# A change to a kernel

A Trainium2 kernel in raw Bass. Each change is traced through the code before it is run; then its result is given, and at the end why.

## The inputs

From the reference program:

~~~python
kernel_name = 'mk_seq_preln_d2_jaxref_r8_9247a7'
~~~

The reference program's inputs, by name, type and shape:

~~~text
L0_attn_x: float32 [16, 512, 128]
L0_attn_Wq: float32 [128, 128]
L0_attn_bq: float32 [128]
L0_attn_Wk: float32 [128, 128]
L0_attn_bk: float32 [128]
L0_attn_Wv: float32 [128, 128]
L0_attn_bv: float32 [128]
L0_attn_Wo: float32 [128, 128]
L0_attn_bo: float32 [128]
L0_ffn_rw1: float32 [128, 512]
L0_ffn_rb1: float32 [512]
L0_ffn_rw2: float32 [512, 8]
L0_ffn_rb2: float32 [8]
L0_ffn_W1: float32 [8, 128, 512]
L0_ffn_b1: float32 [8, 512]
L0_ffn_W2: float32 [8, 512, 128]
L0_ffn_b2: float32 [8, 128]
L1_attn_w_qkv: float32 [128, 3072]
L1_attn_w_out: float32 [1024, 128]
L1_attn_b_out: float32 [128]
L1_attn_logit_scale: float32 [16, 1, 1]
L1_ffn_phi_w: float32 [2048, 128]
L1_ffn_phi_b: float32 [2048]
L1_ffn_expert_w: float32 [64, 128, 128]
L1_ffn_expert_b: float32 [64, 128]
~~~

## The kernel

This version passes the check below. Parts that the changes do not touch are left out, as marked.

~~~python
import math
from contextlib import ExitStack
import concourse.bass as bass
from concourse import mybir
ALU = mybir.AluOpType
ACT = mybir.ActivationFunctionType
AX = mybir.AxisListType
F32 = mybir.dt.float32
BF16 = mybir.dt.bfloat16
F16 = mybir.dt.float16
F32R = mybir.dt.float32r
P = 128
D = 128
BATCHES = 16
SEQ = 512
TILES = SEQ // P
HEADS = 16
LN_EPS = 1e-5
HD = D // HEADS
PARTS_Q = (0, 0, 0, 1, 1, 2)
PARTS_K = (0, 1, 2, 0, 1, 0)
ROW_ALIBI = len(PARTS_Q) * HD
ROW_MAX = ROW_ALIBI + 3
ROWS = ROW_MAX + 2
ST_AT = {0: 0, 1: 512, 3: 896, 2: 1024}
ST_COLS = 1280
VW = HD + 1
GROUP = 4
GROUPS = HEADS // GROUP
GW = P // GROUP
REPLICAS = len(PARTS_Q) + len(PARTS_K)
WEIGHT_LOADS = 11 + 1 + 4
MAX_HEADS = range(3, 12)
MAX_UNITS = [(qt, h, max(1, 4 // (qt + 1))) for qt in range(TILES) for h in range(0, HEADS, max(1, 4 // (qt + 1)))]
def order_of_work(after, front, back, first):
    units = iter(range(len(MAX_UNITS)))
    spread = sum(len(steps_of_head(h)) for h in MAX_HEADS)
    steps, taken = 0, 0
    work = []
    for h in range(HEADS):
        between = []
        if h == 0 and back:
            between.append(("values", 0))
        if h == 1 and back and not first:
            between.append(("turn_out", 0))
        if h == 2 and back and not first:
            between.append(("project", 0))
        if h == 12 and front:
            between.append(("turn_shifts", 0))
        if h == 13 and after:
            between.append(("turn_rows", 0))
        if h == 14 and after:
            between.append(("queries_keys", 0))
        for n, step in enumerate(steps_of_head(h)):
            if back:
                work.append(step)
            if n == 0:
                work += between
            if front and h in MAX_HEADS:
                steps += 1
                upto = steps * len(MAX_UNITS) // spread
                work += [("max", next(units)) for _ in range(upto - taken)]
                taken = upto
        if back and h % GROUP == 2 and h > GROUP:
            work.append(("turn", h // GROUP - 1))
        if h == MAX_HEADS[-1]:
            work += [("shifts", 0)] * front + [("rows", 0)] * after
    if back:
        work += [("attend", (GROUPS - 1, kt)) for kt in range(TILES)] + [("turn", GROUPS - 1)]
    return work
def steps_of_head(h):
    attends = [("attend", (h // GROUP - 1, kt)) for kt in range(TILES)] if h % GROUP == 0 and h else []
    return [("scores", h), *attends[:2], ("second_scores", h), *attends[2:], ("last_scores", h)]
def above_zero(eng, sem, value):
    if not isinstance(value, int) or value > 0:
        eng.wait_ge(sem, value)
class Memory:
    def __init__(self, nc, ctx):
        self.nc, self.ctx, self.sems = nc, ctx, []
        ctx.callback(self.give_back_semaphores)
    def sb(self, name, shape, dt=F32):
        return self.ctx.enter_context(self.nc.sbuf_tensor(name, shape, dt))
    def ps(self, name, shape, dt=F32):
        return self.ctx.enter_context(self.nc.psum_tensor(name, shape, dt))
    def sem(self, name):
        self.sems.append(self.nc.alloc_semaphore(name))
        return self.sems[-1]
    def give_back_semaphores(self):
        if self.sems:
            self.nc.clear_and_free_semaphores(self.sems)
            self.nc.all_engine_barrier()
class LayerNorm:
    def __init__(self, mem, tag, tiles=TILES):
        self.tiles = tiles
        self.stats = mem.sb(f"{tag}_stats", [P, tiles, 6])
        self.mv = mem.sb(f"{tag}_mv", [P, tiles, 2])
        self.rstd = mem.sb(f"{tag}_rstd", [P, tiles])
        self.stats_ready = mem.sem(f"{tag}_stats_ready")
        self.mv_ready = mem.sem(f"{tag}_mv_ready")
        self.var = mem.sb(f"{tag}_var", [P, tiles])
        self.power = mem.sb(f"{tag}_power", [P, tiles])
        self.eps = mem.sb(f"{tag}_eps", [P, tiles])
        self.carrier = mem.sb(f"{tag}_carrier", [P, 1])
        self.power_ready = mem.sem(f"{tag}_power_ready")
        self.var_ready = mem.sem(f"{tag}_var_ready")
        self.rstd_ready = mem.sem(f"{tag}_rstd_ready")
        self.ready = mem.sem(f"{tag}_ready")
    def set_up(self, nc, pool):
        nc.gpsimd.memset(self.power[:, :], -0.5).then_inc(self.power_ready, 1)
        nc.gpsimd.memset(self.eps[:, :], LN_EPS).then_inc(self.power_ready, 1)
        pool.wait_ge(self.power_ready, 2)
    def take_rstd(self, nc, pool, b):
        pool.wait_ge(self.mv_ready, b + 1)
        nc.gpsimd.tensor_tensor(self.var[:, :], self.mv[:, :, 1], self.eps[:, :], ALU.add).then_inc(self.var_ready, 1)
        pool.wait_ge(self.var_ready, b + 1)
        nc.gpsimd.tensor_tensor(self.rstd[:, :], self.var[:, :], self.power[:, :], ALU.pow).then_inc(self.rstd_ready, 1)
    def run(self, nc, dve, rows, out, b):
        self.take_statistics(nc, dve, rows, b)
        self.normalise(nc, dve, rows, out, b)
    def take_statistics(self, nc, dve, rows, b):
        for t in range(self.tiles):
            last = nc.vector.bn_stats(self.stats[:, t, :], rows(t))
        last.then_inc(self.stats_ready, 1)
        dve.wait_ge(self.stats_ready, b + 1)
        nc.vector.tensor_copy(self.carrier[:, :], self.stats[:, 0, 0:1])
        for t in range(self.tiles):
            last = nc.vector.bn_aggr(self.mv[:, t, :], self.stats[:, t, :])
        last.then_inc(self.mv_ready, 1)
    def normalise(self, nc, dve, rows, out, b):
        dve.wait_ge(self.rstd_ready, b + 1)
        for t in range(self.tiles):
            last = nc.vector.tensor_scalar(out[:, t, :], rows(t), self.mv[:, t, 0:1], self.rstd[:, t:t + 1],
                                           ALU.subtract, ALU.mult)
        last.then_inc(self.ready, 1)
def stage_causal_attention(nc, X, ident, x_in, w, c):
    with ExitStack() as ctx:
        mem = Memory(nc, ctx)
        sb, ps, sem = mem.sb, mem.ps, mem.sem
        wq, wk, wo = (sb(n, [D, D]) for n in ("a_wq", "a_wk", "a_wo"))
        wv = sb("a_wv", [D, HEADS * VW])
        bq, bk = sb("a_bq", [P, 1]), sb("a_bk", [P, 1])
        bv = sb("a_bv", [P, HEADS * VW])
        bo = sb("a_bo", [1, D])
        ones = sb("a_ones", [1, P])
        identb = sb("a_identb", [P, P], BF16)
        mask_qk = sb("a_mask_qk", [P, P], BF16)
        mask_kq = sb("a_mask_kq", [P, P], BF16)
        xn = sb("a_xn", [P, TILES, D])
        xnT = [sb(f"a_xnT{i}", [D, SEQ]) for i in range(2)]
        full = [sb(f"a_full_{n}", [P, SEQ]) for n in "qk"]
        rest = [sb(f"a_rest_{n}", [P, SEQ]) for n in "qk"]
        parts = [sb(f"a_parts_{n}", [P, 3, SEQ], BF16) for n in "qk"]
        heads_q = [sb(f"a_heads_q{i}", [ROWS, HEADS, SEQ], BF16) for i in range(2)]
        heads_k = [sb(f"a_heads_k{i}", [ROWS, HEADS, SEQ], BF16) for i in range(2)]
        parts_dram = nc.dram_tensor("a_parts_dram", [2, P, 3, SEQ], BF16).ap()
        v = sb("a_v", [P, TILES, HEADS * GW])
        neg_max = sb("a_neg_max", [P, TILES, HEADS])
        max_parts = sb("a_max_parts", [P, TILES, 2, HEADS], BF16)
        maxT = sb("a_maxT", [2 * HEADS, SEQ], BF16)
        probs = [sb(f"a_probs{i}", [P, GROUP, ST_COLS]) for i in range(2)]
        group_out = [sb(f"a_group_out{i}", [P, SEQ]) for i in range(2)]
        rsum = sb("a_rsum", [P, TILES, GROUP])
        heads_out = sb("a_heads_out", [P, TILES, D])
        outT = sb("a_outT", [D, SEQ])
        ps_st = ps("a_ps_st", [P, 3 * 512])
        ps_max = ps("a_ps_max", [P, 2, 512])
        ps_out = ps("a_ps_out", [P, 2, 512])
        ps_misc = ps("a_ps_misc", [P, 512])
        ln = LayerNorm(mem, "a_ln")
        x0_loaded, x_loaded, w_loaded = sem("a_x0_loaded"), sem("a_x_loaded"), sem("a_w_loaded")
        ones_ready = sem("a_ones_ready")
        xnT_made, xnT_ready = sem("a_xnT_made"), sem("a_xnT_ready")
        q_made, k_made = sem("a_q_made"), sem("a_k_made")
        made = [q_made, k_made]
        full_ready = [sem(f"a_full_{n}_ready") for n in "qk"]
        hi_ready = [sem(f"a_hi_{n}_ready") for n in "qk"]
        rest_ready = [sem(f"a_rest_{n}_ready") for n in "qk"]
        mid_ready = [sem(f"a_mid_{n}_ready") for n in "qk"]
        lo_ready = [sem(f"a_lo_{n}_ready") for n in "qk"]
        parts_stored = sem("a_parts_stored")
        heads_loaded = [sem(f"a_heads_loaded{i}") for i in range(2)]
        max_made, max_taken = sem("a_max_made"), sem("a_max_taken")
        max_hi_ready, max_parts_ready = sem("a_max_hi_ready"), sem("a_max_parts_ready")
        maxT_made, maxT_ready = sem("a_maxT_made"), sem("a_maxT_ready")
        max_rows_loaded = [sem(f"a_max_rows_loaded{i}") for i in range(2)]
        v_made, v_ready = sem("a_v_made"), sem("a_v_ready")
        st_a_made, st_b_made = sem("a_st_a_made"), sem("a_st_b_made")
        exp_a_done, exp_b_done = sem("a_exp_a_done"), sem("a_exp_b_done")
        av_done = sem("a_av_done")
        v_zeroed = sem("a_v_zeroed")
        group_out_ready, group_turned = sem("a_group_out_ready"), sem("a_group_turned")
        rsum_ready, heads_out_ready = sem("a_rsum_ready"), sem("a_heads_out_ready")
        outT_made, outT_ready = sem("a_outT_made"), sem("a_outT_ready")
        proj_made, x_added = sem("a_proj_made"), sem("a_x_added")
        loads = [(wq, w["wqT"]), (wk, w["wkT"]), (wo, w["woT"]), (wv, w["wvT"]), (bq, w["bq"]), (bk, w["bk"]),
                 (bo, w["bo"]), (identb, c["ident_bf16"]), (mask_qk, c["mask_qk"]), (mask_kq, c["mask_kq"]),
                 (ident, c["ident"])]
        x_view = x_in.rearrange("b (t p) d -> p (b t) d", p=P)
        with nc.Block() as block:
            def pipeline(eng, step):
                step(0, None, None, 1, 0, None, None)
                step(1, 0, None, 0, 0, 0, None)
                step(2, 1, 0, 1, 1, 0, 0)
                with eng.Fori(0, (BATCHES - 4) // 2) as i:
                    step(2 * i + 3, 2 * i + 2, 2 * i + 1, 0, i + 1, i + 1, i)
                    step(2 * i + 4, 2 * i + 3, 2 * i + 2, 1, i + 2, i + 1, i + 1)
                step(BATCHES - 1, BATCHES - 2, BATCHES - 3, 0, BATCHES // 2 - 1, BATCHES // 2 - 1, BATCHES // 2 - 2)
                step(None, BATCHES - 1, BATCHES - 2, 1, None, BATCHES // 2 - 1, BATCHES // 2 - 1)
                step(None, None, BATCHES - 1, 0, None, None, BATCHES // 2 - 1)
            def work_of(after, front, back):
                return order_of_work(after is not None, front is not None, back is not None,
                                     isinstance(back, int) and back == 0)
            @block.sync
            def _(sp):
                sp.dma_start(X[:, 0:TILES, :], x_view[:, 0:TILES, :]).then_inc(x0_loaded, 16)
                for dst, src in loads:
                    sp.dma_start(dst[:, :], src).then_inc(w_loaded, 16)
                sp.dma_start(bv[:, :], w["bv"].partition_broadcast(P)).then_inc(w_loaded, 16)
                for i in range(2):
                    sp.dma_start(heads_k[i][ROW_ALIBI:ROWS, :, :], c["rows_k"]).then_inc(w_loaded, 16)
                    sp.dma_start(heads_q[i][ROW_ALIBI:ROW_MAX, :, :], c["rows_q"]).then_inc(w_loaded, 16)
                sp.dma_start(X[:, TILES:, :], x_view[:, TILES:, :]).then_inc(x_loaded, 16)
                def step(after, b, bb, par, ka, kb, kbb):
                    if b is not None:
                        sp.wait_ge(maxT_ready, b + 1)
                        for part in range(2):
                            sp.dma_start(heads_q[par][ROW_MAX + part:ROW_MAX + part + 1, :, :],
                                         maxT[part * HEADS:(part + 1) * HEADS, :])\
                                .then_inc(max_rows_loaded[par], 16)
                    if after is not None:
                        for n in range(2):
                            sp.wait_ge(lo_ready[n], after + 1)
                            sp.dma_start(parts_dram[n], parts[n][:, :, :]).then_inc(parts_stored, 16)
# ... lines 234 to 280 left out
                def add_to_x(b):
                    dve.wait_ge(proj_made, b + 1)
                    rows = X[:, bass.ds(TILES * b, TILES), :]
                    nc.vector.tensor_tensor(rows, ps_misc[:, :].rearrange("p (t d) -> p t d", t=TILES), rows, ALU.add)\
                        .then_inc(x_added, 1)
                def split_shifts(b):
                    dve.wait_ge(max_taken, len(MAX_UNITS) * (b + 1))
                    above_zero(dve, maxT_made, b)
                    nc.vector.tensor_copy(max_parts[:, :, 0, :], neg_max[:, :, :]).then_inc(max_hi_ready, 1)
                    dve.wait_ge(max_hi_ready, b + 1)
                    nc.vector.tensor_tensor(max_parts[:, :, 1, :], neg_max[:, :, :], max_parts[:, :, 0, :],
                                            ALU.subtract).then_inc(max_parts_ready, 1)
                def keep_values(bb):
                    dve.wait_ge(v_made, bb + 1)
                    for half in range(2):
                        for t in range(2):
                            last = nc.vector.tensor_tensor(
                                v[:, 2 * half + t, :].rearrange("p (h c) -> p h c", c=GW)[:, :, 0:VW],
                                ps_out[:, half, t * HEADS * VW:(t + 1) * HEADS * VW].rearrange("p (h c) -> p h c", c=VW),
                                bv[:, :].rearrange("p (h c) -> p h c", c=VW), ALU.add)
                    last.then_inc(v_ready, 1)
# ... lines 302 to 335 left out
                def group_to_sbuf(b, j):
                    seen = GROUPS * b + j
                    act.wait_ge(av_done, seen + 1)
                    above_zero(act, group_turned, seen - 1)
                    nc.scalar.activation(group_out[j % 2][:, :], ps_out[:, j % 2, :], ACT.Copy).then_inc(group_out_ready, 1)
                def outT_to_sbuf(b):
                    act.wait_ge(outT_made, b + 1)
                    above_zero(act, proj_made, b)
                    nc.scalar.activation(outT[:, :], ps_misc[:, :], ACT.Copy).then_inc(outT_ready, 1)
                def shifts_to_sbuf(b, par, kbb):
                    act.wait_ge(maxT_made, b + 1)
                    if kbb is not None:
                        act.wait_ge(max_rows_loaded[1 - par], 32 * (kbb + 1))
                    nc.scalar.activation(maxT[:, :], ps_misc[0:2 * HEADS, 0:SEQ // 2].bitcast(BF16), ACT.Copy)\
                        .then_inc(maxT_ready, 1)
                def rows_to_sbuf(after, par):
                    act.wait_ge(xnT_made, after + 1)
                    nc.scalar.activation(xnT[1 - par][:, :], ps_misc[:, :], ACT.Copy).then_inc(xnT_ready, 1)
# ... lines 354 to 394 left out
                def turn_out(b):
                    pe.wait_ge(heads_out_ready, GROUPS * (b + 1))
                    for t in range(TILES):
                        last = nc.tensor.transpose(ps_misc[:, t * P:(t + 1) * P], heads_out[:, t, :], ident[:, :])
                    last.then_inc(outT_made, 1)
                def project(b):
                    pe.wait_ge(outT_ready, b + 1)
                    for t in range(TILES):
                        dst = ps_misc[:, t * D:(t + 1) * D]
                        mm(dst, outT[:, t * P:(t + 1) * P], wo[:, :], start=True, stop=False)
                        last = mm(dst, ones[0:1, :], bo[:, :], start=False, stop=True)
                    last.then_inc(proj_made, 1)
# ... lines 407 to 421 left out
                    def tile(kt):
                        at, cols = ST_AT[kt], SEQ - kt * P
                        mm(ps_st[:, at:at + cols], k[0:ROWS, h, kt * P:(kt + 1) * P], q[0:ROWS, h, kt * P:SEQ],
                           start=True, stop=False)
                        return mm(ps_st[:, at:at + P], identb[:, :], mask_kq[:, :], start=False, stop=True)
# ... lines 427 to 446 left out
                def operands_of_attention(bb, j, seen):
                    if j == 0:
                        pe.wait_ge(v_ready, bb + 1)
                    pe.wait_ge(exp_a_done, HEADS * bb + (j + 1) * GROUP)
                    pe.wait_ge(exp_b_done, HEADS * bb + (j + 1) * GROUP)
                    above_zero(pe, group_out_ready, seen - 1)
                def turn(after, b, bb, j):
                    seen = GROUPS * bb + j
                    pe.wait_ge(group_out_ready, seen + 1)
                    above_zero(pe, heads_out_ready, seen)
                    if j == 0:
                        above_zero(pe, x_added, bb)
                    if j == 2 and after is not None:
                        pe.wait_ge(xnT_ready, after + 1)
                    elif j == 2 and b is not None:
                        pe.wait_ge(maxT_ready, b + 1)
                    for t in range(TILES):
                        last = nc.tensor.transpose(ps_misc[:, t * P:(t + 1) * P], group_out[j % 2][:, t * P:(t + 1) * P],
                                                   ident[:, :])
                    last.then_inc(group_turned, 1)
                def make_values(bb, par):
                    above_zero(pe, group_out_ready, GROUPS * bb)
                    for t in range(TILES):
                        at = (t % 2) * HEADS * VW
                        last = mm(ps_out[:, t // 2, at:at + HEADS * VW], xnT[par][:, t * P:(t + 1) * P], wv[:, :],
                                  start=True, stop=True)
                    last.then_inc(v_made, 1)
                def turn_shifts(b, bb):
                    pe.wait_ge(max_parts_ready, b + 1)
                    if bb is not None:
                        pe.wait_ge(heads_out_ready, GROUPS * bb + 2)
                    for t in range(TILES):
                        last = nc.tensor.transpose(
                            ps_misc[0:2 * HEADS, t * P // 2:(t + 1) * P // 2].bitcast(BF16),
                            max_parts[:, t, :, :].rearrange("p a h -> p (a h)"), identb[:, :])
                    last.then_inc(maxT_made, 1)
                def turn_rows(after, b):
                    pe.wait_ge(ln.ready, after + 1)
                    if b is not None:
                        pe.wait_ge(maxT_ready, b + 1)
                    for t in range(TILES):
                        last = nc.tensor.transpose(ps_misc[:, t * P:(t + 1) * P], xn[:, t, :], ident[:, :])
                    last.then_inc(xnT_made, 1)
                def queries_keys(after, par):
                    pe.wait_ge(xnT_ready, after + 1)
                    above_zero(pe, max_taken, len(MAX_UNITS) * after)
                    mm(ps_max[:, 0, :], wq[:, :], xnT[par][:, :], start=True, stop=True).then_inc(q_made, 1)
                    mm(ps_max[:, 1, :], wk[:, :], xnT[par][:, :], start=True, stop=True).then_inc(k_made, 1)
# ... lines 495 to 520 left out
                def operands_there(b, par, kb):
                    pe.wait_ge(heads_loaded[par], 16 * REPLICAS * (kb + 1))
                    for n in range(2):
                        pe.wait_ge(full_ready[n], b + 1)
# ... lines 525 to 527 left out
EXPERTS = 8
FF = 512
FF_TILES = FF // P
UNITS = 1 + EXPERTS
HIDDEN_RING = 3
ACT_TILES = 3
TOP_K = 2
def stage_experts(nc, X, ident, w, c):
    with ExitStack() as ctx:
# ... lines 537 to 581 left out
        ADDS = EXPERTS + 1
# ... lines 583 to 586 left out
        BIAS_AFTER, ROWS_AFTER = 2, 4
        with nc.Block() as block:
            @block.sync
            def _(sp):
                for dst, src in router_loads:
                    sp.dma_start(dst, src).then_inc(router_loaded, 16)
                sp.dma_start(w1_in[:, 1:, :], w["W1"].rearrange("e d f -> d e f")).then_inc(w1_loaded, 16)
                for dst, src in loads:
                    sp.dma_start(dst, src).then_inc(w_loaded, 16)
            @block.gpsimd
            def _(pool):
                nc.gpsimd.memset(ones[:, :], 1.0).then_inc(ones_ready, 1)
                ln.set_up(nc, pool)
                ln.take_rstd(nc, pool, 0)
                with pool.Fori(1, BATCHES) as b:
                    ln.take_rstd(nc, pool, b)
            @block.vector
            def _(dve):
                def rows(b):
                    return lambda t: X[:, bass.ds(TILES * b + t, 1), :].rearrange("p o d -> p (o d)")
                def rectify(b, u):
                    above_zero(dve, unit_done, UNITS * b + u - 2)
                    for f in range(ACT_TILES, FF_TILES):
                        dve.wait_ge(hidden_made, FF_TILES * (UNITS * b + u) + f + 1)
                        nc.vector.tensor_scalar(hidden[u % HIDDEN_RING][:, f, :], ps_hidden[:, f, :], b1[:, u, f:f + 1],
                                                0.0, ALU.add, ALU.max).then_inc(dve_rectified, 1)
# ... lines 613 to 662 left out
                def add_bias(b):
                    dve.wait_ge(bias_made, b + 1)
                    dve.wait_ge(added, ADDS * b + BIAS_AFTER + 1)
                    x = X[:, bass.ds(TILES * b, TILES), :]
                    nc.vector.tensor_tensor(x, ps_rows[:, :].rearrange("p (t d) -> p t d", t=TILES), x, ALU.add)\
                        .then_inc(added, 1)
# ... lines 669 to 683 left out
                def rows_rest(b):
                    dve.wait_ge(xnT_high_ready, b + 1)
                    nc.vector.tensor_tensor(xnT[1][:, :], ps_rows[:, :], xnT[0][:, :], ALU.subtract).then_inc(xnT_ready, 1)
# ... lines 687 to 701 left out
                def rectify(b, u):
                    above_zero(act, unit_done, UNITS * b + u - 2)
                    for f in range(ACT_TILES):
                        act.wait_ge(hidden_made, FF_TILES * (UNITS * b + u) + f + 1)
                        nc.scalar.activation(hidden[u % HIDDEN_RING][:, f, :], ps_hidden[:, f, :], ACT.Relu,
                                             bias=b1[:, u, f:f + 1]).then_inc(act_rectified, 1)
                def rows_to_sbuf(b):
                    act.wait_ge(xnT_made, b + 1)
                    above_zero(act, hidden_made, FF_TILES * UNITS * b)
                    nc.scalar.activation(xnT[0][:, :], ps_rows[:, :], ACT.Copy).then_inc(xnT_high_ready, 1)
# ... lines 712 to 732 left out
                def turn_rows(b):
                    pe.wait_ge(ln.ready, b + 1)
                    above_zero(pe, added, ADDS * (b - 1) + BIAS_AFTER + 2 if not isinstance(b, int) or b else 0)
                    for t in range(TILES):
                        last = nc.tensor.transpose(ps_rows[:, t * P:(t + 1) * P], xn[:, t, :], ident[:, :])
                    last.then_inc(xnT_made, 1)
# ... lines 739 to 773 left out
                def gated_bias(b):
                    pe.wait_ge(gate_ready, b + 1)
                    for t in range(TILES):
                        last = nc.tensor.transpose(ps_rows[0:EXPERTS, t * P:(t + 1) * P], gate[:, t, :], ident[:, :])
                    last.then_inc(gateT_made, 1)
                    pe.wait_ge(gateT_ready, b + 1)
                    for t in range(TILES):
                        last = mm(ps_rows[:, t * D:(t + 1) * D], gateT[:, t * P:(t + 1) * P], b2[:, :], start=True, stop=True)
                    last.then_inc(bias_made, 1)
# ... lines 783 to 801 left out
CHEADS = 16
CHD = 64
CINNER = CHEADS * CHD
PAIR_TILES = CINNER // P
NORM_FLOOR = 1e-12
MAX_SCALE = 100.0
LOG_MAX_SCALE = math.log(MAX_SCALE)
EXP_ROOM = 75.0
BANK_HEADS = 512 // CHD
BANK_PAIRS = 512 // P
RAWS = 4
QK_TILES = 2 * PAIR_TILES
QK_BANKS = 2 * CINNER // 512
V_BANKS = TILES * CINNER // 512
VC = CHD + 1
STEPS = CHEADS
LEAD = 2
UNIT = 256.0
STATISTICS_STEP = 7
NORMALISE_STEP = 9
TURN_STEP = STEPS - LEAD - 1
def stage_cosine_attention(nc, X, ident, w, c):
    with ExitStack() as ctx:
# ... lines 825 to 871 left out
        ROWS_OF = (slice(0, CHD), slice(CHD, P))
        def place(i):
            t, g = i // QK_BANKS, i % QK_BANKS
            is_key, g = g >= QK_BANKS // 2, g % (QK_BANKS // 2)
            return slice(g * BANK_PAIRS, (g + 1) * BANK_PAIRS), slice(t * P, (t + 1) * P), is_key
        def values_piece(front, back, s):
            half = 1 if s < STEPS // 2 else 0
            b = back if half else front
            if s % 2 == 0 or b is None:
                return None
            t = s % (STEPS // 2) // 2
            return b, t, half, V_BANKS * b + TILES * half + t
# ... lines 884 to 894 left out
        def piece(after, front, i):
            b, i = (front, i) if i < QK_TILES else (after, i - QK_TILES)
            return None if b is None else (b, i, QK_TILES * b + i)
        def head(back, old, h):
            b, h = (back, h) if h >= 0 else (old, h + CHEADS)
            return None if b is None else (b, h, CHEADS * b + h)
        with nc.Block() as block:
            @block.sync
            def _(sp):
                for dst, src in loads:
                    sp.dma_start(dst, src).then_inc(w_loaded, 16)
# ... lines 906 to 912 left out
                def add_bias(b):
                    pool.wait_ge(ln.ready, b + 1)
                    x = X[:, bass.ds(TILES * b, TILES), :]
                    nc.gpsimd.tensor_tensor(x, x, b_out[:, :].unsqueeze(1).to_broadcast([P, TILES, D]), ALU.add)\
                        .then_inc(bias_added, 1)
# ... lines 918 to 939 left out
                def rows_of(b):
                    return lambda t: X[:, bass.ds(TILES * b + t, 1), :].rearrange("p o d -> p (o d)")
# ... lines 942 to 967 left out
                def square_sum(b, i, seen):
                    dve.wait_ge(square_ready, seen + 1)
                    above_zero(dve, inverse_ready, seen - 1)
                    nc.vector.tensor_reduce(norm2[i % 2][:, :], square[i % 2][:, :].rearrange("p (h d) -> p h d", d=CHD),
                                            AX.X, ALU.add).then_inc(norm2_ready, 1)
                    dve.wait_ge(norm2_ready, seen + 1)
                    nc.vector.tensor_scalar(norm2[i % 2][:, :], norm2[i % 2][:, :], NORM_FLOOR ** 2, UNIT ** -2, ALU.max, ALU.mult)\
                        .then_inc(limited_ready, 1)
                def unit_length(b, i):
                    dve.wait_ge(inverse_ready, QK_TILES * b + i + 1)
                    rows = raw[i % RAWS][:, :].rearrange("p (h d) -> p h d", d=CHD)
                    nc.vector.tensor_tensor(rows, rows, inverse[i % 2][:, :].unsqueeze(2).to_broadcast([P, BANK_HEADS, CHD]),
                                            ALU.mult).then_inc(unit_ready, 1)
# ... lines 981 to 1006 left out
                def head_to_sbuf(b, h, number):
                    dve.wait_ge(out_made, number + 1)
                    above_zero(dve, y_made, TILES * (number - 1))
                    nc.vector.tensor_copy(outT[h % 2][:, :], ps_out[0:VC, :]).then_inc(outT_ready, 1)
# ... lines 1011 to 1029 left out
                def piece_to_sbuf(b, par, i):
                    pairs, tokens, is_key = place(i)
                    whole = ps_front[:, :].rearrange("p (j t) -> p j t", j=BANK_PAIRS)
                    high = (keys if is_key else queries)[par]
                    act.wait_ge(turned, QK_TILES * b + i + 1)
                    for odd in range(2):
                        own = ROWS_OF[odd]
                        last = nc.scalar.activation(high[own, pairs, odd, tokens], whole[own, :, :], ACT.Copy)
                    last.then_inc(qkT_high_ready, 1)
                def exponentials(bb, h, half):
                    act.wait_ge(scores_made, 2 * (CHEADS * bb + h) + half + 1)
                    above_zero(act, out_made, CHEADS * bb + h - 1)
                    nc.scalar.activation(probs[h % 2][:, 2 * half:2 * half + 2, :], ps_scores[:, 2 * half:2 * half + 2, :],
                                         ACT.Exp, bias=shift[:, h:h + 1], scale=unit_scale[:, h:h + 1]).then_inc(exp_done, 1)
# ... lines 1044 to 1083 left out
                def in_parts(out, left, right):
                    mm(out, left[0], right[0], start=True, stop=False)
                    mm(out, left[0], right[1], start=False, stop=False)
                    return mm(out, left[1], right[0], start=False, stop=True)
                def scores(bb, par, h, half):
                    own, pair, odd = ROWS_OF[h % 2], h // 2, h % 2
                    above_zero(pe, exp_done, 2 * (CHEADS * bb + h) + half - 1)
                    for kt in range(2 * half, 2 * half + 2):
                        key, out = keys[par][:, pair, odd, kt * P:(kt + 1) * P], ps_scores[:, kt, :]
                        mm(out, key, queries[par][:, pair, odd, :], start=True, stop=False)
                        last = mm(out, keys[par][own, pair, odd, kt * P:(kt + 1) * P], queries_low[par][own, pair, :],
                                  start=False, stop=True)
                    last.then_inc(scores_made, 1)
# ... lines 1097 to 1105 left out
                def head_there(bb, h):
                    half = CHEADS // 2
                    if h < 0:
                        above_zero(pe, outT_ready, half * bb)
                    elif h % 2:
                        pe.wait_ge(outT_ready, half * bb + h // 2 + 1)
                    else:
                        pe.wait_ge(act_outT_ready, half * bb + h // 2 + 1)
                def project(bb, h, number, t):
                    seen = TILES * number + t
                    if t == 0:
                        head_there(bb, h)
                    above_zero(pe, y_added, seen - 1)
                    mm(ps_y[:, t % 2, 0:D + 1], outT[h % 2][:, t * P:(t + 1) * P], w_out[:, h, :], start=True, stop=True)\
                        .then_inc(y_made, 1)
                def after_odd_step(b, bb, s):
                    before = values_piece(b, bb, s - 1)
                    if before:
                        pe.wait_ge(v_ready, before[3] + 1)
                    else:
                        pe.wait_ge(qkT_ready, QK_TILES * b + s)
# ... lines 1127 to 1197 left out
SEXPERTS = 64
SLOTS = 32
ALL_SLOTS = SEXPERTS * SLOTS
SLOT_TILES = ALL_SLOTS // P
TILE_EXPERTS = P // SLOTS
ROW_TILES = BATCHES * TILES
HALF = ALL_SLOTS // 2
BANK = 512
BANKS = ALL_SLOTS // BANK
BANK_TILES = BANK // P
SLOT_LOW, SLOT_HIGH = -33000.0, 65000.0
def stage_slots(nc, X, ident, w, c, out):
    with ExitStack() as whole:
# ... lines 1211 to 1225 left out
        def logits(mm, ps_logits, rows, bank):
            cols = slice(bank * BANK, (bank + 1) * BANK)
            mm(ps_logits[:, cols], rows[0][:, :], phiT[0][:, cols], start=True, stop=False)
            mm(ps_logits[:, cols], rows[0][:, :], phiT[1][:, cols], start=False, stop=False)
            mm(ps_logits[:, cols], rows[1][:, :], phiT[0][:, cols], start=False, stop=False)
            return mm(ps_logits[:, cols], ones[:, :], bias[:, cols], start=False, stop=True)
        def tiles_in_pairs(eng, step, lag):
            for n in range(4):
                step(n, n % 2)
            with eng.Fori(2, ROW_TILES // 2 - 1) as i:
                step(2 * i, 0)
                step(2 * i + 1, 1)
            for n in range(ROW_TILES - 2, ROW_TILES + lag):
                step(n, n % 2)
        def tiles_in_threes(eng, step, lag):
            for n in range(4):
                step(n, n % 3)
            with eng.Fori(0, (ROW_TILES - 7) // 3) as i:
                for j in range(4, 7):
                    step(3 * i + j, j % 3)
            for n in range(ROW_TILES - 3, ROW_TILES + lag):
                step(n, n % 3)
        def rows_rest(pool, sems, n, i):
            high_ready, ready = sems
            pool.wait_ge(high_ready, n + 1)
            nc.gpsimd.tensor_tensor(rowsT[i][1][:, :], xnT[:, bass.ds(P * n, P)], rowsT[i][0][:, :], ALU.subtract)\
                .then_inc(ready, 1)
        def there(n):
            return not isinstance(n, int) or 0 <= n < ROW_TILES
        with ExitStack() as ctx:
# ... lines 1256 to 1274 left out
            LN_GROUPS = 4
            GROUP_BATCHES = BATCHES // LN_GROUPS
# ... lines 1277 to 1292 left out
            with nc.Block() as block:
# ... lines 1294 to 1340 left out
                def _(dve):
# ... lines 1342 to 1357 left out
                    def invert(n, buf, half):
                        seen = 2 * n + half
                        dve.wait_ge(exp_done, seen + 1)
                        above_zero(dve, weights_ready, seen - 1)
                        e = expd3[buf][:, half * HALF:(half + 1) * HALF].rearrange("p (e s) -> p e s", s=SLOTS)
                        nc.vector.tensor_reduce(total[:, half, :], e, AX.X, ALU.add).then_inc(total_ready, 1)
                        dve.wait_ge(total_ready, seen + 1)
                        nc.vector.reciprocal(total[:, half, :], total[:, half, :]).then_inc(inverse_ready, 1)
                    def step(n, buf):
                        if there(n):
                            shift(n, buf, 0)
                        if there(n - 1 if isinstance(n, int) else n):
                            invert(n - 1, (buf + 2) % 3, 1)
                        if there(n):
                            shift(n, buf, 1)
                            invert(n, buf, 0)
# ... lines 1374 to 1389 left out
                    dve.wait_ge(experts_loaded, 16 * (TILE_EXPERTS + 1))
                    for bank in range(BANKS):
                        tiles = slice(bank * BANK_TILES, (bank + 1) * BANK_TILES)
                        dve.wait_ge(experts_made, bank + 1)
                        last = nc.vector.tensor_tensor(slot_out[:, tiles, :], ps_slots[:, tiles, :], expert_b[:, tiles, :], ALU.add)
                    last.then_inc(slot_out_ready, 1)
                @block.scalar
                def _(act):
# ... lines 1398 to 1400 left out
                    for b in range(BATCHES):
                        act.wait_ge(xnT_made, b + 1)
                        nc.scalar.activation(xnT[:, SEQ * b:SEQ * (b + 1)], ps_logits[:, b % BANKS * BANK:(b % BANKS + 1) * BANK],
                                             ACT.Copy).then_inc(xnT_ready, 1)
                        if b == GROUP_BATCHES - 1:
# ... lines 1406 to 1408 left out
                            act.wait_ge(bias_split, 4)
                            nc.scalar.activation(bias_parts[2], bias_row, ACT.Copy).then_inc(bias_split, 1)
                    act.wait_ge(xnT_ready, BATCHES)
                    act.wait_ge(phiT_ready, 1)
                    def fetch(n, buf):
                        above_zero(act, logits_made, 2 * (n - 2))
                        nc.scalar.activation(rowsT[buf][0][:, :], xnT[:, bass.ds(P * n, P)], ACT.Copy).then_inc(rowsT_high_ready, 1)
                    def step(n, buf):
                        for half in range(2):
                            cols = slice(half * HALF, (half + 1) * HALF)
                            act.wait_ge(shifted, 2 * n + half + 1)
                            nc.scalar.activation(expd3[buf][:, cols], expd3[buf][:, cols], ACT.Exp).then_inc(exp_done, 1)
                            if half == 0 and there(n + 2 if isinstance(n, int) else n):
                                fetch(n + 2, (buf + 2) % 3)
                    fetch(0, 0)
                    fetch(1, 1)
                    tiles_in_threes(act, step, 0)
                    act.wait_ge(slot_normed, 1)
                    nc.scalar.activation(slots[:, :, :], slots[:, :, :], ACT.Tanh).then_inc(slot_tanh, 1)
                    act.wait_ge(slotsT_made, 1)
                    nc.scalar.activation(slotsT[:, :], ps_logits[:, :], ACT.Copy).then_inc(slotsT_ready, 1)
                @block.tensor
                def _(pe):
                    mm = nc.tensor.matmul
                    for b in range(BATCHES):
                        pe.wait_ge(ln.ready, b // GROUP_BATCHES + 1)
                        above_zero(pe, xnT_ready, b - BANKS + 1)
                        for t in range(TILES):
                            at = b % BANKS * BANK + t * P
                            last = nc.tensor.transpose(ps_logits[:, at:at + P], xn_all[:, TILES * b + t, :], ident[:, :])
                        last.then_inc(xnT_made, 1)
                    pe.wait_ge(xnT_ready, BATCHES)
                    pe.wait_ge(bias_loaded, 48)
                    pe.wait_ge(phiT_ready, 1)
                    pe.wait_ge(ones_ready, 3)
                    pe.wait_ge(zeros_ready, 1)
                    def all_slots_plus_nothing(start, stop):
                        for bank in range(BANKS):
                            last = mm(ps_slots[:, bank * BANK_TILES:(bank + 1) * BANK_TILES, :].rearrange("p s d -> p (s d)"),
                                      zeros[:, 0:P], zeros[:, :], start=start, stop=stop)
                        return last
                    all_slots_plus_nothing(True, False)
                    def step(n, buf):
                        m = n - 2
                        for half in range(2):
                            if there(n):
                                pe.wait_ge(rowsT_ready, n + 1)
                                above_zero(pe, shifted, 2 * n + half - 1)
                                logits(mm, ps_logits, rowsT[buf], 2 * half)
                                logits(mm, ps_logits, rowsT[buf], 2 * half + 1).then_inc(logits_made, 1)
                            if there(m if isinstance(n, int) else n):
                                pe.wait_ge(weights_ready, 2 * m + half + 1)
                                for s in range(half * SLOT_TILES // 2, (half + 1) * SLOT_TILES // 2):
                                    last = mm(ps_slots[:, s, :], expd3[(buf + 1) % 3][:, s * P:(s + 1) * P],
                                              xn_all[:, bass.ds(m, 1), :].rearrange("p o d -> p (o d)"), start=False, stop=False)
                                if half == 1:
                                    last.then_inc(mixed, 1)
                    tiles_in_threes(pe, step, 2)
                    all_slots_plus_nothing(False, True).then_inc(slots_made, 1)
                    pe.wait_ge(slot_tanh, 1)
                    for s in range(SLOT_TILES):
                        last = nc.tensor.transpose(ps_logits[:, s * P:(s + 1) * P], slots[:, s, :], ident[:, :])
                    last.then_inc(slotsT_made, 1)
                    pe.wait_ge(slotsT_ready, 1)
                    pe.wait_ge(experts_loaded, 16 * (TILE_EXPERTS + 1))
                    for n in range(SEXPERTS):
                        s, j = n // TILE_EXPERTS, n % TILE_EXPERTS
                        last = mm(ps_slots[j * SLOTS:(j + 1) * SLOTS, s, :], slotsT[:, n * SLOTS:(n + 1) * SLOTS],
                                  expert_w[:, n, :], start=True, stop=True)
                        if n % (SEXPERTS // BANKS) == SEXPERTS // BANKS - 1:
                            last.then_inc(experts_made, 1)
        with ExitStack() as ctx:
            mem = Memory(nc, ctx)
            sb, ps, sem = mem.sb, mem.ps, mem.sem
            weights = [sb(f"d_weights{i}", [P, ALL_SLOTS]) for i in range(2)]
            weightsT = [sb(f"d_weightsT{i}", [P, SLOT_TILES, P]) for i in range(2)]
            ps_logits = ps("d_ps_logits2", [P, ALL_SLOTS])
            ps_turn = ps("d_ps_turn", [P, 2, BANK])
            ps_out = ps("d_ps_out", [P, BANK])
            rowsT_high_ready, rowsT_ready, logits_made, peak_ready, shifted, exp_done = (
                sem(f"d2_{n}") for n in ("rowsT_high_ready", "rowsT_ready", "logits_made", "peak_ready", "shifted", "exp_done"))
            total_ready, inverse_ready, weights_ready, turned, weightsT_ready, mixed, added = (
                sem(f"d2_{n}") for n in ("total_ready", "inverse_ready", "weights_ready", "turned", "weightsT_ready", "mixed", "added"))
            stored, half_peak_ready = sem("d2_stored"), sem("d2_half_peak_ready")
            out_view = out.rearrange("b (t p) d -> p (b t) d", p=P)
            with nc.Block() as block:
                @block.sync
                def _(sp):
                    def store(n):
                        sp.wait_ge(added, n + 1)
                        sp.dma_start(out_view[:, bass.ds(n, 1), :], X[:, bass.ds(n, 1), :]).then_inc(stored, 16)
                    store(0)
                    with sp.Fori(1, ROW_TILES) as n:
                        store(n)
                    sp.wait_ge(stored, 16 * ROW_TILES)
                @block.gpsimd
                def _(pool):
                    rest = (rowsT_high_ready, rowsT_ready)
                    rows_rest(pool, rest, 0, 0)
                    rows_rest(pool, rest, 1, 1)
                    def step(n, par):
                        if there(n + 2 if isinstance(n, int) else n):
                            rows_rest(pool, rest, n + 2, par)
                        if there(n):
                            pool.wait_ge(inverse_ready, n + 1)
                            pool.wait_ge(exp_done, n + 1)
                            above_zero(pool, turned, BANKS * (n - 1))
                            nc.gpsimd.tensor_tensor(
                                weights[par][:, :].rearrange("p (e s) -> p e s", s=SLOTS),
                                expd[par][:, :].rearrange("p (e s) -> p e s", s=SLOTS),
                                total[:, 0, :].unsqueeze(1).to_broadcast([P, SEXPERTS, SLOTS]), ALU.mult).then_inc(weights_ready, 1)
                    tiles_in_pairs(pool, step, 0)
                @block.vector
                def _(dve):
                    def half_peak(n, half):
                        dve.wait_ge(logits_made, 2 * n + half + 1)
                        nc.vector.tensor_reduce(peak[:, half, :], ps_logits[:, half * HALF:(half + 1) * HALF]
                                                .rearrange("p (e s) -> p s e", s=SLOTS), AX.X, ALU.max).then_inc(half_peak_ready, 1)
                    def shift(n, par):
                        dve.wait_ge(half_peak_ready, 2 * (n + 1))
                        nc.vector.tensor_tensor(peak[:, 0, :], peak[:, 0, :], peak[:, 1, :], ALU.max).then_inc(peak_ready, 1)
                        dve.wait_ge(peak_ready, n + 1)
                        above_zero(dve, weights_ready, n - 1)
                        nc.vector.tensor_tensor(expd[par][:, :].rearrange("p (e s) -> p e s", s=SLOTS),
                                                ps_logits[:, :].rearrange("p (e s) -> p e s", s=SLOTS),
                                                peak[:, 0, :].unsqueeze(1).to_broadcast([P, SEXPERTS, SLOTS]),
                                                ALU.subtract).then_inc(shifted, 1)
                    def invert(n, par):
                        dve.wait_ge(exp_done, n + 1)
                        above_zero(dve, weights_ready, n)
                        nc.vector.tensor_reduce(total[:, 0, :], expd[par][:, :].rearrange("p (e s) -> p s e", s=SLOTS),
                                                AX.X, ALU.add).then_inc(total_ready, 1)
                        dve.wait_ge(total_ready, n + 1)
                        nc.vector.reciprocal(total[:, 0, :], total[:, 0, :]).then_inc(inverse_ready, 1)
                    def add(n):
                        dve.wait_ge(mixed, n + 1)
                        x = X[:, bass.ds(n, 1), :].rearrange("p o d -> p (o d)")
                        nc.vector.tensor_tensor(x, ps_out[:, 0:D], x, ALU.add).then_inc(added, 1)
                    def step(n, par):
                        if there(n):
                            half_peak(n, 1)
                            shift(n, par)
                        if there(n - 2 if isinstance(n, int) else n):
                            add(n - 2)
                        if there(n + 1 if isinstance(n, int) else n):
                            half_peak(n + 1, 0)
                        if there(n):
                            invert(n, par)
                    half_peak(0, 0)
                    tiles_in_pairs(dve, step, 2)
                @block.scalar
                def _(act):
                    def fetch(n, par):
                        above_zero(act, logits_made, 2 * (n - 1))
                        nc.scalar.activation(rowsT[par][0][:, :], xnT[:, bass.ds(P * n, P)], ACT.Copy).then_inc(rowsT_high_ready, 1)
                    def step(n, par):
                        if there(n):
                            act.wait_ge(shifted, n + 1)
                            nc.scalar.activation(expd[par][:, :], expd[par][:, :], ACT.Exp).then_inc(exp_done, 1)
                        if there(n + 2 if isinstance(n, int) else n):
                            fetch(n + 2, par)
                        if there(n - 1 if isinstance(n, int) else n):
                            for bank in range(BANKS):
                                copy(n - 1, 1 - par, bank)
                    def copy(n, par, bank):
                        act.wait_ge(turned, BANKS * n + bank + 1)
                        above_zero(act, mixed, n - 1)
                        tiles = slice(bank * BANK_TILES, (bank + 1) * BANK_TILES)
                        nc.scalar.activation(weightsT[par][:, tiles, :],
                                             ps_turn[:, bank % 2, :].rearrange("p (s t) -> p s t", t=P), ACT.Copy)\
                            .then_inc(weightsT_ready, 1)
                    fetch(0, 0)
                    fetch(1, 1)
                    tiles_in_pairs(act, step, 1)
                @block.tensor
                def _(pe):
                    mm = nc.tensor.matmul
                    def turn(n, par, bank):
                        above_zero(pe, weightsT_ready, BANKS * n + bank - 1)
                        for j in range(BANK_TILES):
                            s = bank * BANK_TILES + j
                            last = nc.tensor.transpose(ps_turn[:, bank % 2, j * P:(j + 1) * P], weights[par][:, s * P:(s + 1) * P],
                                                       ident[:, :])
                        last.then_inc(turned, 1)
                    def step(n, par):
                        back = there(n - 2 if isinstance(n, int) else n)
                        m = n - 2
                        if there(n):
                            pe.wait_ge(rowsT_ready, n + 1)
                            above_zero(pe, shifted, n)
                        for half in range(2):
                            if there(n):
                                logits(mm, ps_logits, rowsT[par], 2 * half)
                                logits(mm, ps_logits, rowsT[par], 2 * half + 1).then_inc(logits_made, 1)
                            if back and half == 0:
                                pe.wait_ge(weights_ready, m + 1)
                            if back:
                                turn(m, par, 2 * half)
                                turn(m, par, 2 * half + 1)
                        if back:
                            pe.wait_ge(weightsT_ready, BANKS * (m + 1))
                            above_zero(pe, added, m)
                            for s in range(SLOT_TILES):
                                last = mm(ps_out[:, 0:D], weightsT[par][:, s, :], slot_out[:, s, :],
                                          start=(s == 0), stop=(s == SLOT_TILES - 1))
                            last.then_inc(mixed, 1)
                    tiles_in_pairs(pe, step, 2)
def build(nc, x_in, w, c, out):
    with ExitStack() as ctx:
        mem = Memory(nc, ctx)
        X = mem.sb("x_rows", [P, BATCHES * TILES, D])
        ident = mem.sb("ident", [P, P])
        stage_causal_attention(nc, X, ident, x_in, w, c)
        stage_experts(nc, X, ident, w, c)
        stage_cosine_attention(nc, X, ident, w, c)
        stage_slots(nc, X, ident, w, c, out)
def laid_out(a):
    import numpy as np
    bfloat16 = "bfloat16"
    w = {}
    w["wqT"], w["wkT"], w["woT"] = (np.ascontiguousarray(a[f"L0_attn_W{n}"].T) for n in "qko")
    wv = np.zeros((D, HEADS, VW), np.float32)
    wv[:, :, :HD] = a["L0_attn_Wv"].T.reshape(D, HEADS, HD)
    w["wvT"] = wv.reshape(D, HEADS * VW)
    bv = np.ones((HEADS, VW), np.float32)
    bv[:, :HD] = a["L0_attn_bv"].reshape(HEADS, HD)
    w["bv"] = bv.reshape(HEADS * VW)
    w["bq"], w["bk"] = (a[f"L0_attn_b{n}"].reshape(D, 1) for n in "qk")
    w["bo"] = a["L0_attn_bo"].reshape(1, D)
    c = {}
    c["ident"] = np.eye(P, dtype=np.float32)
    c["ident_bf16"] = np.eye(P).astype(bfloat16)
    after = np.triu(np.ones((P, P)), 1)
    c["mask_qk"] = (-1e30 * after).astype(bfloat16)
    c["mask_kq"] = (-1e30 * after.T).astype(bfloat16)
    slopes = np.array([2.0 ** (-(h + 1) / 2) for h in range(HEADS)], np.float32)
    decay = slopes[:, None] * np.arange(SEQ, dtype=np.float32)
    rows = []
    for _ in range(3):
        rows.append(decay.astype(bfloat16))
        decay = decay - rows[-1].astype(np.float32)
    one = np.ones((HEADS, SEQ), bfloat16)
    c["rows_k"] = np.stack([*rows, one, one])
    c["rows_q"] = np.stack([one, one, one])
    more_layouts(a, w, c)
    return w, c
def kernel(**inputs):
    import numpy as np
    import concourse.bacc as bacc
    from concourse.bass_utils import run_bass_kernel_spmd
    a = {n: np.asarray(x) for n, x in inputs.items()}
    w, c = laid_out(a)
    nc = bacc.Bacc("TRN2", target_bir_lowering=False, num_devices=1)
    arrays, aps = {}, {}
    for kind, named in (("x", {"x": a["L0_attn_x"]}), ("w", w), ("c", c)):
        for n, x in named.items():
            x = np.ascontiguousarray(x)
            arrays[f"in_{kind}_{n}"] = x
            aps[kind, n] = nc.dram_tensor(f"in_{kind}_{n}", x.shape, mybir.dt.from_np(x.dtype), kind="ExternalInput").ap()
    out = nc.dram_tensor("out_dram", a["L0_attn_x"].shape, F32, kind="ExternalOutput").ap()
    build(nc, aps["x", "x"], {n: aps["w", n] for n in w}, {n: aps["c", n] for n in c}, out)
    return run_bass_kernel_spmd(nc, [arrays], core_ids=[0]).results[0]["out_dram"]
def more_layouts(a, w, c):
    import numpy as np
    w["rw1"], w["W1"], w["W2"], w["b2"], w["rw2"] = (a[f"L0_ffn_{n}"] for n in ("rw1", "W1", "W2", "b2", "rw2"))
    w["rb2"] = a["L0_ffn_rb2"].reshape(1, EXPERTS)
    b1 = np.concatenate([a["L0_ffn_rb1"][None], a["L0_ffn_b1"]]).reshape(UNITS, FF_TILES, P)
    w["b1"] = np.ascontiguousarray(b1.transpose(2, 0, 1))
    c["earlier"] = np.tril(np.ones((EXPERTS, EXPERTS), np.float32), -1)
    w["qkv"] = a["L1_attn_w_qkv"]
    out = np.zeros((VC, CHEADS, D + 1), np.float32)
    out[:CHD, :, :D] = a["L1_attn_w_out"].reshape(CHEADS, CHD, D).transpose(1, 0, 2)
    out[CHD, :, D] = 1
    w["out"] = out
    w["b_out"] = a["L1_attn_b_out"]
    w["log_scale"] = a["L1_attn_logit_scale"].reshape(CHEADS)
    w["phiT"] = np.ascontiguousarray(a["L1_ffn_phi_w"].T)
    w["phi_b"] = a["L1_ffn_phi_b"].reshape(1, ALL_SLOTS)
    w["expert_w"], w["expert_b"] = a["L1_ffn_expert_w"], a["L1_ffn_expert_b"]
~~~

## The check

Each version is built for the chip and then run in the instruction-level simulator with its race detector on. The run must end, and the outputs must be finite and agree with the reference within bounds. A version can fail by a data race, a semaphore race, a deadlock, NaN or inf, wrong values, a read of memory that it has not written, or a refusal by the build. The simulator fills memory that was never written with NaN and refuses most reads of bytes that still belong to an earlier tile.

## Change 1, to the kernel above

~~~diff
--- before.py
+++ after.py
@@ -30,7 +30,7 @@
 GW = P // GROUP
 REPLICAS = len(PARTS_Q) + len(PARTS_K)
 WEIGHT_LOADS = 11 + 1 + 4
-MAX_HEADS = range(3, 12)
+MAX_HEADS = range(4, 13)
 MAX_UNITS = [(qt, h, max(1, 4 // (qt + 1))) for qt in range(TILES) for h in range(0, HEADS, max(1, 4 // (qt + 1)))]
 def order_of_work(after, front, back, first):
     units = iter(range(len(MAX_UNITS)))
~~~

### Trace

1. The diff has one hunk. `MAX_HEADS = range(3, 12)` becomes `range(4, 13)`. It feeds `order_of_work` in three places: `spread`, the slots where `("max", ...)` entries go, and `if h == MAX_HEADS[-1]`, which places `("shifts", 0)` and `("rows", 0)`. The entries concern `ps_max`, `ps_misc`, `neg_max`, `max_parts`, `maxT`, and the semaphores `max_made`, `max_taken`, `max_parts_ready`, `maxT_made`, `maxT_ready` and `ln.ready`. No shape or allocation changes.

2. The units are counted first. In `MAX_UNITS`, qt=0 has head step 4, giving 4 units. qt=1 has step 2, giving 8. qt=2 and qt=3 have step 1, giving 16 each. The total is 44.

3. The old spread is counted next. `steps_of_head(h)` has 3 entries, or 7 where h is a nonzero multiple of 4. Heads 3 to 11 give 7·3 + 2·7 = 35. The last unit follows the last step of head 11, since 35·44//35 = 44. Then `work += [("shifts", 0)] * front + [("rows", 0)] * after` follows head 11. All 44 max entries and the shifts entry therefore precede head 12.

4. The new spread: heads 4 to 12 contain 4, 8 and 12 at 7 steps each, 21 in all, and six others at 3 steps, 18 in all. `spread` is 39. After head 4, `upto` is 7·44//39 = 7. After head 8, steps is 7+9+7 = 23 and `upto` is 25. After head 11, steps is 32 and `upto` is 1408//39 = 36. Units 36 to 43, eight of them, fall within head 12. The iterator yields exactly 44, so `next(units)` does not run out.

5. What else sits in head 12? `if h == 12 and front: between.append(("turn_shifts", 0))` is unchanged, and `if n == 0: work += between` places it after the first step, ahead of that step's max entries. After that step `steps` is 33 and 33·44//39 = 37, so unit 36 is the first one behind `turn_shifts`. The list now reads: scores 12, `turn_shifts`, max 36, ..., max 43, last_scores 12, `shifts`. When `back` is false the scores and attends vanish, but `between` and the max entries stay in the same order.

6. Can the tensor queue pass `turn_shifts` early? It opens with `pe.wait_ge(max_parts_ready, b + 1)`. The only printed increment of `max_parts_ready` is in `split_shifts`, on the last `tensor_tensor`. That function first does `dve.wait_ge(max_taken, len(MAX_UNITS) * (b + 1))`, which for b=0 is 44.

7. Can `max_taken` reach 44 while the tensor engine waits? `take_max`, the `batch` dispatch and the code producing the max products are left out, and are not guessed at in detail. The printed lines give `max_taken` 44 counts per batch and name 44 max units in the shared list. A unit's scores need matmuls, which the tensor queue issues in list order. With 36 units issued, `max_taken` can reach at most 36, short of 44.

8. First trips: `step(0, None, None, ...)` has `front` false, so it has no max, shifts or `turn_shifts`. It has `rows` after head 12 and `turn_rows` at head 13, still in producer-first order. `queries_keys` at head 14 follows, so the prologue proceeds. `step(1, 0, None, ...)` has front b=0. The tensor queue issues units 0 to 35, then waits for `max_parts_ready >= 1`. The vector queue takes 36 units and waits for unit 36 or for `max_taken >= 44`. Neither can move.

9. Does an earlier batch leave spare counts? None exists at b=0, as both semaphores start at zero. In a middle trip, b=5 would need `max_parts_ready >= 6`, again from a `split_shifts` needing 264 takes with only 5·44+36 = 256 possible. The last front, b=15, has the same shape: 704 needed, 696 possible.

10. Could a race appear before the stop? At b=0 with `back` None there are no scores, attends or `turn` entries beside the max units. `ps_misc` is used only by `turn_rows(0)`, whose evacuation is awaited through `xnT_ready` in `queries_keys`. `queries_keys(0)` writes `ps_max`, and `operands_there` waits for `full_ready`. The shift of heads adds no earlier unordered pair in the printed lines.

11. Weighing: the circular wait is tensor `turn_shifts` on `max_parts_ready`, vector `split_shifts` on `max_taken`, and the missing takes on the eight max units queued behind `turn_shifts`. It holds on every schedule and is met in the second pipeline step. The remaining doubt is only the unseen dispatch. The forecast is a deadlock.

Verdict before the run: it deadlocks (chance of passing: 3 in 100).

### Result

The version deadlocked.

~~~text
DeadlockException: Deadlock detected!
simulate(): machine quiescent with 56 timeline(s) still parked — deadlock:
  core 0 I-1469: parked on SemWait { wait: SyncWait { sync_type: semaphore, id: 131, ant_name: Some("a_maxT_made"), wait_mode: sem_ge_imm, wait_value: Some(1), wait_reg: None }, receive_overhead_ns: 8 }
  core 0 I-229: parked on SemWait { wait: SyncWait { sync_type: semaphore, id: 101, ant_name: Some("a_ln_mv_ready"), wait_mode: sem_ge_imm, wait_value: Some(2), wait_reg: None }, receive_overhead_ns: 35 }
  core 0 I-2325: parked on SemWait { wait: SyncWait { sync_type: semaphore, id: 130, ant_name: Some("a_max_parts_ready"), wait_mode: sem_ge_imm, wait_value: Some(1), wait_reg: None }, receive_overhead_ns: 29 }
[cut]
~~~

## Why change 1 failed

Another version passed the same check. Against the failing version:

~~~diff
--- before.py
+++ after.py
@@ -30,7 +30,7 @@
 GW = P // GROUP
 REPLICAS = len(PARTS_Q) + len(PARTS_K)
 WEIGHT_LOADS = 11 + 1 + 4
-MAX_HEADS = range(4, 13)
+MAX_HEADS = range(4, 11)
 MAX_UNITS = [(qt, h, max(1, 4 // (qt + 1))) for qt in range(TILES) for h in range(0, HEADS, max(1, 4 // (qt + 1)))]
 def order_of_work(after, front, back, first):
     units = iter(range(len(MAX_UNITS)))
@@ -1606,9 +1606,10 @@
                                 turn(m, par, 2 * half)
                                 turn(m, par, 2 * half + 1)
                         if back:
-                            pe.wait_ge(weightsT_ready, BANKS * (m + 1))
                             above_zero(pe, added, m)
                             for s in range(SLOT_TILES):
+                                if s % BANK_TILES == 0:
+                                    pe.wait_ge(weightsT_ready, BANKS * m + s // BANK_TILES + 1)
                                 last = mm(ps_out[:, 0:D], weightsT[par][:, s, :], slot_out[:, s, :],
                                           start=(s == 0), stop=(s == SLOT_TILES - 1))
                             last.then_inc(mixed, 1)
~~~

In `order_of_work`, `turn_shifts` stays fixed at `h == 12`, put after that head's first step. With `MAX_HEADS = range(4, 13)` the 44 max units spread over 39 steps. After head 11, 32·44//39 = 36 are listed, so eight follow `turn_shifts`, and `("shifts", 0)` comes only after head 12.

At the first front batch, b = 0, the tensor queue stops in `turn_shifts` at `pe.wait_ge(max_parts_ready, b + 1)`, which is I-2325 waiting for 1. Only `split_shifts` raises it, after `dve.wait_ge(max_taken, len(MAX_UNITS) * (b + 1))`, that is 44. At most 36 units have been issued. The scalar engine then parks on `a_maxT_made` ≥ 1 (I-1469). I-229, on `a_ln_mv_ready` ≥ 2, is likely `take_rstd` for batch 1, starved by the vector queue.

The rule comes from the code: a wait must not precede, in its own queue, the work its producer needs. `range(4, 11)` has 29 steps and puts all 44 units and `shifts` before head 12, which cures it. The original `range(3, 12)` also ended before head 12.

A chip would hang too: the Trainium skill says matmuls keep program order and lists unsatisfiable semaphore waits as a cause of hangs. No chip was run.

The trace in hindsight. The forecast was right, by the real cause. Steps 4 and 5 decided it: 36 units after head 11, unit 36 behind `turn_shifts`. Steps 6 to 8 closed the circle, and their wait on `max_parts_ready` for 1 matches the message. They did not name the scalar engine's wait on `a_maxT_made`, which follows from the same stop. The recount gives 44 units, spreads 35 and 39, 256 against 264, and 696 against 704, as written. One detail of step 5 is false: `last_scores` of head 12 is listed before the last max units, not after all of them. After the sixth step of that head `upto` is 38·44//39 = 42, so units 42 and 43 follow `last_scores`, and `shifts` comes after them. All eight units still stand behind `turn_shifts`, so the forecast does not change. Steps 7 and 8 leaned on the left-out dispatch and `take_max`, where the max matmuls and the increments of `max_taken` stand. The result settles that doubt: the run parked at batch 0, and no race was reported before it.

To carry over. When a change moves the range over which one kind of work is spread in a shared order list, recount how many units precede each entry with a fixed place. Every unit in the entry's own queue that its wait needs must be listed before it.
